# A change to a kernel

A Trainium2 kernel in Tile. Each change is traced through the code before it is run; then its result is given, and at the end why.

## The kernel

This version passes the check below. Parts that the changes do not touch are left out, as marked.

~~~python
from contextlib import ExitStack
import numpy as np
import concourse.bass as bass
import concourse.tile as tile
from concourse import mybir
from concourse._compat import with_exitstack
F32 = mybir.dt.float32
I32 = mybir.dt.int32
AF = mybir.ActivationFunctionType
ALU = mybir.AluOpType
AX = mybir.AxisListType
PSUM = bass.MemoryType.PSUM
DRAM = bass.MemoryType.DRAM
EngineType = mybir.EngineType
ORDERED = {EngineType.PE, EngineType.DVE, EngineType.Activation, EngineType.Pool, EngineType.SP}
P = 128
W = 256
HEADS = 4
DH = 32
NREL = 23
SCALE = DH ** -0.5
NEG = -1.0e30
NPAIR = 16
XC = 131
XW = 272
DEN_LOW, DEN_HIGH = 1.0e-24, 1.0e36
def host_constants():
# ... lines 28 to 41 left out
    hot = np.zeros((HEADS, 32, 64), np.float32)
# ... lines 43 to 53 left out
    for e in range(2):
        keep[:, 6 * e : 6 * e + 6, e, 0] = 1.0
        keep[:, 12:18, e, 0] = 1.0
        keep[:, 18 + e, e, 1] = 1.0
    sel = np.zeros((4, 32, P), np.float32)
    for ch in range(P):
        sel[:, ch % 8, ch] = 1.0
    return {
        "c_ident": ident,
        "c_sel": sel.reshape(P, P),
        "c_gavg": gavg,
        "c_kb": kb.reshape(P, 60),
        "c_flag": flag.reshape(2, 4 * NPAIR, 32),
        "c_hot": hot.reshape(P, 64),
        "c_keep": keep.reshape(P, 4),
    }
class Norms:
    def __init__(self, nc, glob, small, gavg, ns):
        self.nc, self.glob, self.small, self.gavg, self.ns = nc, glob, small, gavg, ns
    def new(self, name, tag):
        return self.glob.tile([P, self.ns * 4, 6], F32, tag=tag, name=name)
    def chunk(self, st, n, t):
        for c in range(t.shape[1] // 2):
            self.nc.vector.bn_stats(
                st[:, n + c, :], t[:, 2 * c : 2 * c + 2, :].rearrange("p a w -> p (a w)")
            )
    def group(self, st, ps_pool, name):
        nc, glob, small, gavg = self.nc, self.glob, self.small, self.gavg
        mv = small.tile([P, 2], F32, tag="mv", name=f"mv_{name}")
        nc.vector.bn_aggr(mv, st.rearrange("p n k -> p (n k)"))
        pm = ps_pool.tile([P, 512], F32, tag="pj", name=f"pm_{name}")
        nc.tensor.matmul(pm[:, 0:1], gavg, mv[:, 0:1], start=True, stop=True)
        mean = glob.tile([P, 1], F32, tag=f"mean_{name}", name=f"mean_{name}")
        nc.vector.tensor_copy(mean, pm[:, 0:1])
        d = small.tile([P, 1], F32, tag="d", name=f"d_{name}")
        nc.vector.tensor_sub(d, mv[:, 0:1], mean)
        q = small.tile([P, 1], F32, tag="q", name=f"q_{name}")
        nc.vector.tensor_mul(q, d, d)
        nc.vector.tensor_add(q, q, mv[:, 1:2])
        pv = ps_pool.tile([P, 512], F32, tag="pj", name=f"pv_{name}")
        nc.tensor.matmul(pv[:, 0:1], gavg, q, start=True, stop=True)
        v = small.tile([P, 1], F32, tag="v", name=f"v_{name}")
        nc.vector.tensor_scalar(v, pv[:, 0:1], 1e-5, None, ALU.add)
        sd = small.tile([P, 1], F32, tag="sd", name=f"sd_{name}")
        nc.scalar.activation(sd, v, AF.Sqrt)
        r0 = small.tile([P, 1], F32, tag="r0", name=f"r0_{name}")
# ... lines 100 to 103 left out
        rstd = glob.tile([P, 1], F32, tag=f"rstd_{name}", name=f"rstd_{name}")
        nc.vector.reciprocal(rstd, r0)
        return mean, rstd
def attention_fast(tc, io, x1_d, norm, st_x, st_y, tags, ends):
    nc = tc.nc
    x = io["x"]
    NB, _, H, _ = x.shape
    NS = H // 8
    NU = 2 * NB * NS
    with ExitStack() as l0:
        cst = l0.enter_context(tc.tile_pool(name="f_cst", bufs=1))
        ps_pj = l0.enter_context(tc.tile_pool(name="f_pj", bufs=4, space=PSUM))
        ps_s = l0.enter_context(tc.tile_pool(name="f_s", bufs=1, space=PSUM))
        def cload(name, src, shape):
            t = cst.tile(shape, F32, tag=f"f_{name}", name=f"f_{name}")
            nc.sync.dma_start(t, src)
            return t
        wqkvT = cload("wqkvT", io["w_qkvT"], [P, 3 * P])
        woT = cload("woT", io["w_outT"], [P, P])
        hot = cload("hot", io["c_hot"], [P, 64])
        keep = cload("keep", io["c_keep"], [P, 4])
        wq_s = cst.tile([P, P], F32, tag="f_wq_s", name="f_wq_s")
        nc.scalar.mul(wq_s, wqkvT[:, 0:P], SCALE)
        wkT = wqkvT[:, P : 2 * P]
        wvT = wqkvT[:, 2 * P : 3 * P]
        xn = [cst.tile([P, 2, 2, XC, 6], F32, tag=f"f_xn{i}", name=f"f_xn{i}") for i in range(2)]
        kt = [
            [cst.tile([P, 2, XC, 6], F32, tag=f"f_kt{r}{i}", name=f"f_kt{r}{i}") for i in range(2)]
            for r in range(2)
        ]
        vt = cst.tile([P, NPAIR, HEADS, 2, 33], F32, tag="f_vt", name="f_vt")
        sc = [ps_s.tile([P, 512], F32, tag=f"s{h}", name=f"f_s{h}") for h in range(HEADS)]
        xq = cst.tile([P, 4, 4, 4, 2 * NPAIR], F32, tag="f_xq", name="f_xq")
        wb = cst.tile([P, 4, 4, HEADS, 32], F32, tag="f_wb", name="f_wb")
        for i in range(2):
            nc.gpsimd.memset(xn[i], 0.0)
            for r in range(2):
                nc.gpsimd.memset(kt[r][i], 0.0)
        nc.gpsimd.memset(vt, 0.0)
        for c in range(2):
            nc.gpsimd.memset(vt[64 * c : 64 * c + 64, :, :, c, 32:33], 1.0)
        nc.gpsimd.memset(wb, 0.0)
        with ExitStack() as setup:
            sp = setup.enter_context(tc.tile_pool(name="f_setup", bufs=6))
            wq_nat = sp.tile([P, P], F32, tag="wq_nat", name="f_wq_nat", bufs=1)
            nc.sync.dma_start(wq_nat, io["w_q"])
            relT = sp.tile([P, 2 * NREL], F32, tag="relT", name="f_relT", bufs=1)
            nc.sync.dma_start(relT, io["relT"])
            g_rel = sp.tile([P, HEADS, 2 * NREL], F32, tag="g_rel", name="f_g_rel", bufs=1)
            for h in range(HEADS):
                pg = ps_pj.tile([P, 512], F32, tag="pj", name=f"f_pg_{h}")
# ... lines 155 to 168 left out
            for s in range(NS):
                t = sp.tile([P, 8, W], F32, tag="sx", name=f"f_sx_0_{s}")
                nc.sync.dma_start(t, x[0, :, 8 * s : 8 * s + 8, :])
                norm.chunk(st_x[0], 4 * s, t)
        rawp = l0.enter_context(tc.tile_pool(name="f_raw", bufs=4))
        x1p = l0.enter_context(tc.tile_pool(name="f_x1", bufs=2))
        wk = l0.enter_context(tc.tile_pool(name="f_wk", bufs=2))
        raws, norms, qs, cfs, pts, ots, rcs, ons, x1s = ({} for _ in range(9))
        def stats_chunk(b, c):
            t = rawp.tile([P, 4, W], F32, tag="sx", name=f"f_sx_{b}_{c}", bufs=2)
            nc.sync.dma_start(t, x[b, :, 4 * c : 4 * c + 4, :])
            norm.chunk(st_x[b], 2 * c, t)
        def load_rows(k):
            b, s = divmod(k, NS)
            t = rawp.tile([P, 10, W], F32, tag="raw", name=f"f_raw_{k}")
            n = min(10, H - 8 * s)
            nc.sync.dma_start(t[:, 0:n, :], x[b, :, 8 * s : 8 * s + n, :])
            raws[k] = t
        def normalise(k):
            b, s = divmod(k, NS)
            if s == 0:
                norms[b] = norm.group(st_x[b], ps_pj, f"x{b}")
                st_y[b] = norm.new(f"st_y{b}", tags[(2 * b + 2) % 3])
                if b + 1 < NB:
                    st_x[b + 1] = norm.new(f"st_x{b + 1}", tags[(2 * b + 1) % 3])
            mean, rstd = norms[b]
            cur, prev = xn[k % 2], xn[(k + 1) % 2]
            cells = cur.rearrange("p r c j i -> p (r c) j i")
            if s == 0:
                nc.gpsimd.memset(cells[:, :, :, 0:1], 0.0)
                lo = 0
            else:
                nc.gpsimd.tensor_copy(
                    cells[:, :, :, 0:2], prev.rearrange("p r c j i -> p (r c) j i")[:, :, :, 4:6]
                )
                lo = 1
            hi = min(10, H - 8 * s) // 2
            rows = raws[k].rearrange("p (i r) (j c) -> p c r j i", r=2, c=2)
            for c in range(2):
                nc.vector.tensor_scalar(
                    cur[:, :, c, 1:129, 1 + lo : 1 + hi], rows[:, c, :, :, lo:hi], mean, rstd,
                    ALU.subtract, ALU.mult,
                )
            if hi < 5:
                nc.gpsimd.memset(cells[:, :, :, 1 + hi : 6], 0.0)
        def by_place(k, columns):
            cells = xn[k % 2].rearrange("p r c j i -> p (r c) j i")[:, :, 1:129, 1:5]
            for t2 in columns:
                nc.gpsimd.tensor_copy(xq[:, t2], cells.rearrange("p a (m b) i -> p b i a m", b=4)[:, t2])
        def old_keys(u):
            k, r = divmod(u, 2)
            if k % NS > 0:
                nc.gpsimd.tensor_copy(kt[r][k % 2][:, :, :, 0:2], kt[r][(k + 1) % 2][:, :, :, 4:6])
        def keys(u):
            k, r = divmod(u, 2)
            s = k % NS
            cur, xt = kt[r][k % 2], xn[k % 2]
            def part(c, lo, hi):
                n = hi - lo
                pk = ps_pj.tile([P, 512], F32, tag="pj", name=f"f_pk_{u}_{c}_{lo}")
                nc.tensor.matmul(
                    pk[:, : n * P], wkT, xt[:, r, c, 1:129, lo:hi], start=True, stop=True
                )
                nc.scalar.copy(
                    cur[:, c, 1:129, lo:hi], pk[:, : n * P].rearrange("p (j i) -> p j i", i=n)
                )
            parts = [(c, 0, 2) for c in range(2)] if s == 0 else []
            return [lambda p=p: part(*p) for p in parts + [(c, 2, 6) for c in range(2)]]
        def queries(u):
            k, r = divmod(u, 2)
            q = wk.tile([P, 2, 512], F32, tag="q", name=f"f_q_{u}")
            qs[u] = q
            def part(c):
                pq = ps_pj.tile([P, 512], F32, tag="pj", name=f"f_pq_{u}_{c}")
                nc.tensor.matmul(
                    pq, wq_s, xn[k % 2][:, r, c, 1:129, 1:5], start=True, stop=True
                )
                nc.scalar.copy(q[:, c, :], pq)
            return [lambda c=c: part(c) for c in range(2)]
        def coefficients(k, t2):
            if t2 == 0:
                cfs[k] = wk.tile([P, 4, NPAIR, 2, 4, 4], F32, tag="cf", name=f"f_cf_{k}")
            cf = cfs[k].rearrange("p a n e b t -> p e b t (a n)")
            bank = []
            def part(t1):
                if t1 == 0:
                    bank.append(ps_pj.tile([P, 512], F32, tag="pj", name=f"f_pa_{k}_{t2}"))
                pa = bank[0]
                nc.tensor.matmul(
                    pa[:, P * t1 : P * t1 + P], wb[:, t2, t1].rearrange("p h x -> p (h x)"),
                    xq[:, t2, t1].rearrange("p a m -> p (a m)"), start=True, stop=True,
                )
                if t1 == 3:
                    by_e = pa.rearrange("p (t m e) -> p e t m", t=4, e=2)
                    nc.scalar.activation(
                        cf[:, 0, t2], by_e[:, 0], AF.Identity, bias=keep[:, 1:2], scale=keep[:, 0:1]
                    )
                    nc.vector.tensor_scalar(
                        cf[:, 1, t2], by_e[:, 1], keep[:, 2:3], keep[:, 3:4], ALU.mult, ALU.add
                    )
            return [lambda t=t: part(t) for t in range(4)]
        def values(u, j):
            k, r = divmod(u, 2)
            xt = xn[k % 2].rearrange("p r c j i -> p r c (j i)")
            bank = []
            def part(n):
                if n == 0:
                    bank.append(ps_pj.tile([P, 512], F32, tag="pj", name=f"f_pv_{u}_{j}"))
                pv = bank[0]
                for c in range(2):
                    o = 48 * (4 * j + n)
                    nc.tensor.matmul(
                        pv[64 * c : 64 * c + 64, P * n : P * n + P], xt[:, r, c, o : o + 64], wvT,
                        start=True, stop=True,
                    )
                if n == 3:
                    for c in range(2):
                        rows = slice(64 * c, 64 * c + 64)
                        (nc.vector.tensor_copy if c else nc.scalar.copy)(
                            vt[rows, 4 * j : 4 * j + 4, :, c, 0:32],
                            pv[rows].rearrange("p (n h d) -> p n h d", n=4, h=HEADS),
                        )
            return [lambda n=n: part(n) for n in range(4)]
        def biases(u):
            k, r = divmod(u, 2)
            for h in range(HEADS):
                rows = slice(32 * h, 32 * h + 32)
                for c in range(2):
                    nc.tensor.matmul(
                        sc[h][64 * c : 64 * c + 64, :], hot[rows, :],
                        cfs[k].rearrange("p a n e b t -> p a (n e b t)")[rows, 2 * r + c],
                        start=True, stop=False, skip_group_check=True,
                    )
        def scores(u, half):
            k, r = divmod(u, 2)
            keys_k = kt[r][k % 2].rearrange("p c j i -> p c (j i)")
            for n in range(8 * half, 8 * half + 8):
                for h in range(HEADS):
                    rows = slice(32 * h, 32 * h + 32)
                    for c in range(2):
                        nc.tensor.matmul(
                            sc[h][64 * c : 64 * c + 64, 32 * n : 32 * n + 32],
                            keys_k[rows, c, 48 * n : 48 * n + 64], qs[u][rows, c, 32 * n : 32 * n + 32],
                            start=False, stop=n == NPAIR - 1, skip_group_check=True,
                        )
            if half:
                pts[u] = wk.tile([P, HEADS, 512], F32, tag="p", name=f"f_p_{u}", bufs=1)
                for h in range(HEADS):
                    nc.scalar.activation(pts[u][:, h], sc[h], AF.Exp)
        def attend(u):
            p = pts.pop(u)
            ons[0] = on = wk.tile([P, 2, NPAIR, 32], F32, tag="on", name=f"f_on_{u}", bufs=1)
            k, r = divmod(u, 2)
            if r == 0:
                rcs[0] = wk.tile([P, 2, NPAIR, 2, 1], F32, tag="rc", name=f"f_rc_{k}")
            for lo, hi in ((0, 6), (6, 11), (11, NPAIR)):
                bank = ps_pj.tile([P, 512], F32, tag="pj", name=f"f_o_{u}_{lo}")
                po = bank[:, 0 : 66 * (hi - lo)].rearrange("p (n c d) -> p n c d", c=2, d=33)
                for n in range(lo, hi):
                    for h in range(HEADS):
                        nc.tensor.matmul(
                            po[32 * h : 32 * h + 32, n - lo], p[:, h, 32 * n : 32 * n + 32],
                            vt[:, n, h], start=True, stop=True,
                        )
                rc = rcs[0][:, r, lo:hi]
                nc.vector.reciprocal(rc, po[:, :, :, 32:33])
                nc.vector.tensor_tensor(
                    on[:, :, lo:hi].rearrange("p c n d -> p n c d"), po[:, :, :, 0:32],
                    rc.to_broadcast([P, hi - lo, 2, 32]), ALU.mult,
                )
        def turn(u):
            k, r = divmod(u, 2)
            on = ons[0]
            for c in range(2):
                ot = wk.tile([P, 512], F32, tag=f"ot{c}", name=f"f_ot_{u}_{c}", bufs=1)
                nc.vector.transpose(ot, on[:, c].rearrange("p n d -> p (n d)"))
                ots[u, c] = ot
            if r == 1:
                flat = rcs[0].rearrange("p a b c d -> p (a b c d)")
                ok = wk.tile([P, 4 * NPAIR], F32, tag="ok", name=f"f_ok_{k}")
                nc.vector.tensor_scalar(ok, flat, 1.0 / DEN_HIGH, None, ALU.is_ge)
                nc.vector.scalar_tensor_tensor(ok, flat, 1.0 / DEN_LOW, ok, ALU.is_le, ALU.mult)
                nc.vector.tensor_reduce(ends[:, k : k + 1], ok, AX.X, ALU.min)
        def project(u):
            k, r = divmod(u, 2)
            b, s = divmod(k, NS)
            x1s[u] = x1 = x1p.tile([P, 4, W], F32, tag="x1", name=f"f_x1_{u}")
            for c in range(2):
                py = ps_pj.tile([P, 512], F32, tag="pj", name=f"f_py_{u}_{c}")
                nc.tensor.matmul(py, woT, ots.pop((u, c)), start=True, stop=True)
                nc.vector.tensor_tensor(
                    x1[:, :, c:W:2], py.rearrange("p (m t) -> p t m", t=4), raws[k][:, r:8:2, c:W:2],
                    ALU.add,
                )
            nc.sync.dma_start(x1_d[b][s][:, r:8:2, :], x1)
            if r == 1:
                del raws[k]
        def result_stats(u):
            k, r = divmod(u, 2)
            norm.chunk(st_y[k // NS], 4 * (k % NS) + 2 * r, x1s.pop(u))
        def emit(parts):
            for f in parts:
                f()
        load_rows(0)
        load_rows(1)
        with tc.manual_schedule(engines=ORDERED):
            normalise(0)
            by_place(0, range(4))
            emit(keys(0) + queries(0))
            for t2 in range(4):
                emit(coefficients(0, t2))
            for u in range(NU + 1):
                k, r = divmod(u, 2)
                b, s = divmod(k, NS)
                if u == NU:
                    project(u - 1)
                    result_stats(u - 1)
                    break
                later, more = u + 1 < NU, k + 1 < NB * NS
                if r == 0:
                    if k + 2 < NB * NS:
                        load_rows(k + 2)
                    if more:
                        normalise(k + 1)
                if more:
                    by_place(k + 1, (2 * r, 2 * r + 1))
                if later:
                    old_keys(u + 1)
                biases(u)
                scores(u, 0)
                for j in range(4):
                    emit(values(u, j))
                scores(u, 1)
                if b + 1 < NB and s + 1 < NS:
                    stats_chunk(b + 1, 2 * s + r)
                    if u < 2:
                        stats_chunk(b + 1, 2 * NS - 2 + u)
                if later:
                    emit(keys(u + 1))
                if u > 0:
                    project(u - 1)
                attend(u)
                if more:
                    emit(coefficients(k + 1, 2 * r) + coefficients(k + 1, 2 * r + 1))
                turn(u)
                if u > 0:
                    result_stats(u - 1)
                if later:
                    emit(queries(u + 1))
                del qs[u]
def convolutions_fast(tc, io, x1_d, norm, st_y, out):
    nc = tc.nc
    NB, _, H, _ = io["x"].shape
    NS = H // 8
    with ExitStack() as l1:
        cst = l1.enter_context(tc.tile_pool(name="f_l1c", bufs=1))
        rawp = l1.enter_context(tc.tile_pool(name="f_raw1", bufs=4))
        tp = l1.enter_context(tc.tile_pool(name="f_t1", bufs=2))
        wk = l1.enter_context(tc.tile_pool(name="f_wk1", bufs=2))
        ps_pj = l1.enter_context(tc.tile_pool(name="f_ps_pj1", bufs=1, space=PSUM))
        ps_a = l1.enter_context(tc.tile_pool(name="f_ps_a", bufs=2, space=PSUM))
        ps_g = l1.enter_context(tc.tile_pool(name="f_ps_g", bufs=1, space=PSUM))
        ps_b = l1.enter_context(tc.tile_pool(name="f_ps_b", bufs=1, space=PSUM))
        w1 = cst.tile([P, 5, P], F32, tag="w1", name="w1")
        nc.sync.dma_start(w1, io["w1T"])
        w3 = cst.tile([P, 3], F32, tag="w3", name="w3")
        nc.sync.dma_start(w3, io["w3"])
        w4 = cst.tile([P, 3, 32], F32, tag="w4", name="w4")
        nc.sync.dma_start(w4, io["w4g"])
        sel = cst.tile([P, P], F32, tag="sel", name="sel")
        nc.sync.dma_start(sel, io["c_sel"])
        w1s = cst.tile([P, 2, P], F32, tag="w1s", name="w1s")
        nc.vector.tensor_add(w1s[:, 0], w1[:, 4], w1[:, 3])
        nc.vector.tensor_add(w1s[:, 1], w1[:, 2], w1[:, 1])
        xn = [cst.tile([P, 12, 260], F32, tag=f"xm{i}", name=f"xm{i}") for i in range(2)]
# ... lines 444 to 446 left out
        def load_rows1(b, s):
            if s == 0:
                pre = rawp.tile([P, 8, W], F32, tag="raw", name=f"raw1_{b}_pre")
                nc.sync.dma_start(pre[:, 5:8, :], x1_d[b][0][:, 0:3, :])
                raws[b, -1] = pre
            t = rawp.tile([P, 8, W], F32, tag="raw", name=f"raw1_{b}_{s}")
            nc.sync.dma_start(t[:, 0:5, :], x1_d[b][s][:, 3:8, :])
            if s + 1 < NS:
                nc.sync.dma_start(t[:, 5:8, :], x1_d[b][s + 1][:, 0:3, :])
            raws[b, s] = t
# ... lines 457 to 473 left out
        def start_strip(k):
            b, s = divmod(k, NS)
            if s == 0:
                norms[b] = norm.group(st_y[b], ps_pj, f"y{b}")
            load_rows1(b, s)
            normalise1(b, s, k, *norms[b])
        start_strip(0)
        for k in range(NB * NS):
            b, s = divmod(k, NS)
            xt = xn[k % 2]
            t1 = tp.tile([P, 10, W], F32, tag="t1", name=f"t1_{k}")
            if s == 0:
                nc.gpsimd.memset(t1[:, 0:1, :], 0.0)
                pa = ps_a.tile([P, 512], F32, tag="a", name=f"a_{k}_first")
# ... lines 488 to 498 left out
            sm = tp.tile([P, 6, W], F32, tag="sm", name=f"sm_{k}")
# ... lines 500 to 507 left out
            p0 = wk.tile([P, 4, W], F32, tag="p0", name=f"p0_{k}")
            p1 = tp.tile([P, 5, W], F32, tag="p1", name=f"p1_{k}")
            def taps(name, out, n, terms):
                pa = ps_a.tile([P, 512], F32, tag="a", name=f"a_{k}_{name}")
                for i, (w, rows) in enumerate(terms):
                    nc.tensor.matmul(
                        pa[:, : n * W], w, rows, start=i == 0, stop=i == len(terms) - 1
                    )
                if out is not None:
                    nc.scalar.copy(out.rearrange("p r w -> p (r w)"), pa[:, : n * W])
                return pa
            def rows(j, n=2):
                return xt[:, j : j + 2 * n - 1 : 2, 2 : 2 + W]
            if s == 0:
# ... lines 522 to 548 left out
            pg = ps_g.tile([P, 512], F32, tag="g", name=f"g_{k}")
# ... lines 550 to 556 left out
            t4 = wk.tile([P, 512], F32, tag="t4", name=f"t4_{k}")
            nc.scalar.copy(t4, pg)
            t3 = wk.tile([P, 8, W], F32, tag="t3", name=f"t3_{k}")
# ... lines 560 to 564 left out
            y = wk.tile([P, 8, W], F32, tag="y", name=f"y_{k}")
            for j in range(4):
                pb = ps_b.tile([P, 512], F32, tag=f"b{j}", name=f"b_{k}_{j}")
# ... lines 568 to 580 left out
def kernel_body(tc, io, out):
    nc = tc.nc
    NB, _, H, _ = io["x"].shape
    NS = H // 8
    with ExitStack() as ctx:
        glob = ctx.enter_context(tc.tile_pool(name="f_glob", bufs=1))
        dram = ctx.enter_context(tc.tile_pool(name="f_dram", bufs=1, space=DRAM))
        small = ctx.enter_context(tc.tile_pool(name="f_small", bufs=4))
        gavg = glob.tile([P, P], F32, tag="f_gavg", name="f_gavg")
        nc.sync.dma_start(gavg, io["c_gavg"])
        x1_d = [
            [dram.tile([P, 8, W], F32, tag=f"f_x1_{b}_{s}", name=f"f_x1_{b}_{s}") for s in range(NS)]
# ... lines 593 to 597 left out
        ends = glob.tile([P, NB * NS], F32, tag="f_ends", name="f_ends")
# ... lines 599 to 604 left out
def in_range(tc, glob, ends):
    nc = tc.nc
    with ExitStack() as ctx:
        sp = ctx.enter_context(tc.tile_pool(name="f_range", bufs=1))
        ps = ctx.enter_context(tc.tile_pool(name="f_range_ps", bufs=1, space=PSUM))
        both = sp.tile([P, 1], F32, tag="both", name="both")
        nc.vector.tensor_reduce(both, ends, AX.X, ALU.min)
        ones = sp.tile([P, 1], F32, tag="ones", name="ones")
        nc.vector.memset(ones, 1.0)
        total = ps.tile([P, 512], F32, tag="total", name="total")
        nc.tensor.matmul(total[0:1, 0:1], both, ones, start=True, stop=True)
        good = glob.tile([1, 1], I32, tag="good", name="good")
# ... lines 617 to 619 left out
def tile_halo_attention_then_conv(ctx: ExitStack, tc: tile.TileContext, io, out):
    nc = tc.nc
    x = io["x"]
    NB, _, H, _ = x.shape
    NS = H // 8
    glob = ctx.enter_context(tc.tile_pool(name="glob", bufs=1))
    dram = ctx.enter_context(tc.tile_pool(name="dram", bufs=1, space=DRAM))
    small = ctx.enter_context(tc.tile_pool(name="small", bufs=4))
    def load(name, src, shape):
        t = glob.tile(shape, F32, tag=name, name=name)
        nc.sync.dma_start(t, src)
        return t
    ident = load("ident", io["c_ident"], [P, P])
    gavg = load("gavg", io["c_gavg"], [P, P])
    x1_d = [
        [dram.tile([P, 8, W], F32, tag=f"x1_{b}_{s}", name=f"x1_{b}_{s}") for s in range(NS)]
        for b in range(NB)
    ]
    def new_stats(name, tag):
        return glob.tile([P, NS * 4, 6], F32, tag=tag, name=name)
    def chunk_stats(st, n, t):
        for c in range(t.shape[1] // 2):
            nc.vector.bn_stats(st[:, n + c, :], t[:, 2 * c : 2 * c + 2, :].rearrange("p a w -> p (a w)"))
    def group_norm(st, ps_pool, name):
        mv = small.tile([P, 2], F32, tag="mv", name=f"mv_{name}")
        nc.vector.bn_aggr(mv, st.rearrange("p n k -> p (n k)"))
        pm = ps_pool.tile([P, 512], F32, tag="pj", name=f"pm_{name}")
        nc.tensor.matmul(pm[:, 0:1], gavg, mv[:, 0:1], start=True, stop=True)
        mean = glob.tile([P, 1], F32, tag=f"mean_{name}", name=f"mean_{name}")
        nc.vector.tensor_copy(mean, pm[:, 0:1])
        d = small.tile([P, 1], F32, tag="d", name=f"d_{name}")
        nc.vector.tensor_sub(d, mv[:, 0:1], mean)
        q = small.tile([P, 1], F32, tag="q", name=f"q_{name}")
        nc.vector.tensor_mul(q, d, d)
        nc.vector.tensor_add(q, q, mv[:, 1:2])
        pv = ps_pool.tile([P, 512], F32, tag="pj", name=f"pv_{name}")
        nc.tensor.matmul(pv[:, 0:1], gavg, q, start=True, stop=True)
        v = small.tile([P, 1], F32, tag="v", name=f"v_{name}")
        nc.vector.tensor_scalar(v, pv[:, 0:1], 1e-5, None, ALU.add)
        sd = small.tile([P, 1], F32, tag="sd", name=f"sd_{name}")
        nc.scalar.activation(sd, v, AF.Sqrt)
        r0 = small.tile([P, 1], F32, tag="r0", name=f"r0_{name}")
# ... lines 662 to 665 left out
        rstd = glob.tile([P, 1], F32, tag=f"rstd_{name}", name=f"rstd_{name}")
# ... lines 667 to 669 left out
    with ExitStack() as l0:
        cst = l0.enter_context(tc.tile_pool(name="l0c", bufs=1))
        ps_pj = l0.enter_context(tc.tile_pool(name="ps_pj", bufs=3, space=PSUM))
        ps_s = l0.enter_context(tc.tile_pool(name="ps_s", bufs=2, space=PSUM))
        ps_t = l0.enter_context(tc.tile_pool(name="ps_t", bufs=1, space=PSUM))
        ps_o = l0.enter_context(tc.tile_pool(name="ps_o", bufs=1, space=PSUM))
        def cload(name, src, shape):
            t = cst.tile(shape, F32, tag=name, name=name)
            nc.sync.dma_start(t, src)
            return t
# ... lines 680 to 682 left out
        wq_s = cst.tile([P, P], F32, tag="wq_s", name="wq_s")
# ... lines 684 to 686 left out
        wb = cst.tile([P, 4, 8, HEADS, 32], F32, tag="wb", name="wb")
        xn = [cst.tile([P, 12, XW], F32, tag=f"xn{i}", name=f"xn{i}") for i in range(2)]
        kt = [cst.tile([P, 4, 6, 130], F32, tag=f"kt{i}", name=f"kt{i}") for i in range(2)]
        qbd = [cst.tile([P, NPAIR, HEADS, 4, 8], F32, tag=f"qbd{i}", name=f"qbd{i}") for i in range(2)]
        abd = cst.tile([P, 4, NPAIR, HEADS, 4, 8], F32, tag="abd", name="abd")
        xu = [cst.tile([P, NPAIR, 6, 10], F32, tag=f"xu{i}", name=f"xu{i}") for i in range(2)]
        pt = [cst.tile([P, 8, 64], F32, tag=f"pt{i}", name=f"pt{i}") for i in range(3)]
        vt = [cst.tile([P, 4, HEADS, 33], F32, tag=f"vt{i}", name=f"vt{i}") for i in range(3)]
# ... lines 695 to 707 left out
        sp = setup.enter_context(tc.tile_pool(name="setup", bufs=1))
        wq_nat = sp.tile([P, P], F32, tag="wq_nat", name="wq_nat")
        nc.sync.dma_start(wq_nat, io["w_q"])
        relT = sp.tile([P, 2 * NREL], F32, tag="relT", name="relT")
        nc.sync.dma_start(relT, io["relT"])
        g_rel = sp.tile([P, HEADS, 2 * NREL], F32, tag="g_rel", name="g_rel")
        for h in range(HEADS):
            pg = ps_pj.tile([P, 512], F32, tag="pj", name=f"pg_{h}")
# ... lines 716 to 730 left out
        for s in range(NS):
            t = sp.tile([P, 8, W], F32, tag="sx", name=f"sx_0_{s}", bufs=6)
# ... lines 733 to 735 left out
        rawp = l0.enter_context(tc.tile_pool(name="raw", bufs=3))
        x1p = l0.enter_context(tc.tile_pool(name="x1", bufs=3))
        wk = l0.enter_context(tc.tile_pool(name="wk", bufs=2))
        def stats_chunk(b, c):
            t = rawp.tile([P, 4, W], F32, tag="sx", name=f"sx_{b}_{c}", bufs=2)
            nc.sync.dma_start(t, x[b, :, 4 * c : 4 * c + 4, :])
            chunk_stats(st_x[b], 2 * c, t)
        raws = {}
        def load_rows(b, s):
            if s == 0:
                pre = rawp.tile([P, 2, W], F32, tag="pre", name=f"raw_{b}_pre", bufs=1)
                nc.sync.dma_start(pre, x[b, :, 0:2, :])
                raws[b, -1] = pre
            t = rawp.tile([P, 8, W], F32, tag="raw", name=f"raw_{b}_{s}")
            n = min(8, H - 8 * s - 2)
            nc.sync.dma_start(t[:, 0:n, :], x[b, :, 8 * s + 2 : 8 * s + 2 + n, :])
            raws[b, s] = t
        def normalise(b, s, k, mean, rstd):
            cur, prev = xn[k % 2], xn[(k + 1) % 2]
            if s == 0:
                nc.gpsimd.memset(cur[:, 0:2, :], 0.0)
                nc.vector.tensor_scalar(
                    cur[:, 2:4, 2 : 2 + W], raws[b, -1], mean, rstd, ALU.subtract, ALU.mult
                )
            else:
                nc.gpsimd.tensor_copy(cur[:, 0:4, 0:260], prev[:, 8:12, 0:260])
            n = min(8, H - 8 * s - 2)
            nc.vector.tensor_scalar(
                cur[:, 4 : 4 + n, 2 : 2 + W], raws[b, s][:, 0:n, :], mean, rstd, ALU.subtract, ALU.mult
            )
            if n < 8:
                nc.gpsimd.memset(cur[:, 4 + n : 12, :], 0.0)
        def keys(b, s, k):
            cur, prev = kt[k % 2], kt[(k + 1) % 2]
            xt = xn[k % 2]
            if s > 0:
                nc.gpsimd.tensor_copy(cur[:, :, 0:2, :], prev[:, :, 4:6, :])
            for ab in range(4):
                r, c = ab // 2, ab % 2
                for lo, hi in ((0, 2), (2, 6)) if s == 0 else ((2, 6),):
                    n = hi - lo
                    pk = ps_pj.tile([P, 512], F32, tag="pj", name=f"pk_{k}_{ab}_{lo}")
                    nc.tensor.matmul(
                        pk[:, : n * P], wkT, xt[:, 2 * lo + r : 2 * hi : 2, 2 + c : 2 + W : 2],
                        start=True, stop=True,
                    )
                    nc.scalar.copy(
                        cur[:, ab, lo:hi, 1:129], pk[:, : n * P].rearrange("p (r c) -> p r c", c=P)
                    )
        def unfold(k, ab):
            r, c = ab // 2, ab % 2
            xv = xn[k % 2].rearrange("p r (k c) -> p k r c", c=16)
            nc.gpsimd.tensor_copy(xu[ab % 2][:, :, :, 0:8], xv[:, 0:NPAIR, r : r + 11 : 2, c : c + 15 : 2])
            nc.gpsimd.tensor_copy(xu[ab % 2][:, :, :, 8:10], xv[:, 1 : NPAIR + 1, r : r + 11 : 2, c : c + 3 : 2])
        def biases(k):
            xv = xn[k % 2].rearrange("p r (k c) -> p r c k", c=16)
            for t1 in range(4):
                pa = ps_pj.tile([P, 512], F32, tag="pj", name=f"pa_{k}_{t1}")
                for v in range(8):
                    col = 2 + 8 * (v // 4) + 2 * (v % 4)
                    c, k0 = col % 16, col // 16
                    nc.tensor.matmul(
                        pa[:, 64 * v : 64 * v + 64],
                        wb[:, t1, v].rearrange("p h r -> p (h r)"),
                        xv[:, 2 + 2 * t1 : 4 + 2 * t1, c : c + 2, k0 : k0 + NPAIR],
                        start=True, stop=True,
                    )
                for h in range(HEADS):
                    nc.scalar.copy(
                        abd[32 * h : 32 * h + 16, :, :, h, t1, :].rearrange("p k n v -> p (k n) v"),
                        pa[32 * h : 32 * h + 16, :].rearrange("p (v m) -> p m v", v=8),
                    )
        def queries(k, ab):
            r, c = ab // 2, ab % 2
            pq = ps_pj.tile([P, 512], F32, tag="pj", name=f"pq_{k}_{ab}")
            nc.tensor.matmul(
                pq, wq_s, xn[k % 2][:, 2 + r : 10 : 2, 2 + c : 2 + W : 2], start=True, stop=True
            )
            for h in range(HEADS):
                nc.scalar.copy(
                    qbd[ab % 2][32 * h : 32 * h + 32, :, h].rearrange("p n t v -> p t n v"),
                    pq[32 * h : 32 * h + 32, :].rearrange("p (t n v) -> p t n v", t=4, v=8),
                )
        def values(i):
            k, g = divmod(i, 8)
            ab, half = divmod(g, 2)
            pv = ps_pj.tile([P, 512], F32, tag="pj", name=f"pv_{i}")
            for j in range(8):
                r0 = 64 * (j % 2)
                nc.tensor.matmul(
                    pv[r0 : r0 + 60, P * (j // 2) : P * (j // 2) + P],
                    xu[ab % 2][:, 8 * half + j].rearrange("p r c -> p (r c)"), wvT, start=True, stop=True,
                )
            for r0 in (0, 64):
                (nc.vector.tensor_copy if r0 else nc.scalar.copy)(
                    vt[i % 3][r0 : r0 + 60, :, :, 0:32],
                    pv[r0 : r0 + 60, :].rearrange("p (j h d) -> p j h d", j=4, h=HEADS),
                )
        def scores(i):
            k, g = divmod(i, 8)
            ab, half = divmod(g, 2)
            ps = ps_s.tile([P, 8, 64], F32, tag="s", name=f"s_{i}")
            for j in range(8):
                c0 = 8 * (8 * half + j)
                dst = ps[:, j, 0:60]
                nc.tensor.matmul(
                    dst, qbd[ab % 2][:, 8 * half + j].rearrange("p h t v -> p (h t v)"),
                    kt[k % 2][:, ab, :, c0 : c0 + 10], start=True, stop=False,
                )
                nc.tensor.matmul(
                    dst, abd[:, ab, 8 * half + j].rearrange("p h t v -> p (h t v)"), kb,
                    start=False, stop=True,
                )
            mx = wk.tile([P, 8, 1], F32, tag="mx", name=f"mx_{i}")
            nc.vector.tensor_reduce(mx, ps[:, :, 0:60], AX.X, ALU.max)
            p = pt[i % 3]
            nc.vector.tensor_tensor(p[:, :, 0:60], ps[:, :, 0:60], mx.to_broadcast([P, 8, 60]), ALU.subtract)
            nc.scalar.activation(p[:, :, 0:60], p[:, :, 0:60], AF.Exp)
        pts = {}
        def transposes(i):
            p = pt[i % 3]
            pp = ps_t.tile([P, 4, P], F32, tag="t", name=f"t_{i}")
            for j in range(4):
                nc.tensor.transpose(pp[:, j, :], p[:, 2 * j : 2 * j + 2, :].rearrange("p a b -> p (a b)"), ident)
            t = wk.tile([P, 4, P], F32, tag="ptT", name=f"ptT_{i}")
            if i % 2:
                nc.scalar.copy(t, pp)
            else:
                nc.vector.tensor_copy(t, pp)
            pts[i] = t
        po = {}
        def attend(i):
            half = i % 2
            if half == 0:
                for par in range(2):
                    po[par] = ps_o.tile([P, 8, 33], F32, tag=f"o{par}", name=f"o_{i}_{par}")
            t = pts.pop(i)
            v = vt[i % 3]
            for j in range(4):
                for par in range(2):
                    r0 = 64 * par
                    for h in range(HEADS):
                        nc.tensor.matmul(
                            po[par][32 * h : 32 * h + 32, 4 * half + j, :],
                            t[r0 : r0 + 60, j, 32 * h : 32 * h + 32],
                            v[r0 : r0 + 60, j, h, :],
                            start=True, stop=True,
                        )
        ots = {}
        def head_outputs(i):
            on = wk.tile([P, 8, 2, 32], F32, tag="on", name=f"on_{i}", bufs=1)
            for par in range(2):
                rc = wk.tile([P, 8, 1], F32, tag="rc", name=f"rc_{i}_{par}")
                nc.vector.reciprocal(rc, po[par][:, :, 32:33])
                nc.vector.tensor_tensor(
                    on[:, :, par, :], po[par][:, :, 0:32], rc.to_broadcast([P, 8, 32]), ALU.mult
                )
            ot = wk.tile([P, 512], F32, tag="ot", name=f"ot_{i}")
            nc.vector.transpose(ot, on.rearrange("p a b d -> p (a b d)"))
            ots[i] = ot
        x1s = {}
        def project(i, b, s):
            k, g = divmod(i, 8)
            ab = g // 2
            r, c = ab // 2, ab % 2
            if c == 0:
                x1s[0] = x1p.tile([P, 4, W], F32, tag="x1", name=f"x1_{k}_{r}")
            x1 = x1s[0]
            ot = ots.pop(i)
            py = ps_pj.tile([P, 512], F32, tag="pj", name=f"py_{i}")
            nc.tensor.matmul(
                py, woT, ot.rearrange("p (n t q) -> p t n q", n=NPAIR, t=4), start=True, stop=True
            )
            pr = py.rearrange("p (t c) -> p t c", t=4)
            above = raws[b, s - 1] if s == 0 else raws[b, s - 1][:, 6:8, :]
            nc.vector.tensor_tensor(x1[:, 0, c:W:2], pr[:, 0, :], above[:, r, c:W:2], ALU.add)
            nc.vector.tensor_tensor(
                x1[:, 1:4, c:W:2], pr[:, 1:4, :], raws[b, s][:, r:6:2, c:W:2], ALU.add
            )
            if c == 1:
                nc.gpsimd.dma_start(x1_d[b][s][:, r:8:2, :], x1)
                chunk_stats(st_y[b], 4 * s + 2 * r, x1)
            if ab == 3:
                del raws[b, s - 1]
        norms = {}
        def prepare(k):
            b, s = divmod(k, NS)
            if s == 0:
                norms[b] = group_norm(st_x[b], ps_pj, f"x{b}")
                st_y[b] = new_stats(f"st_y{b}", f"st{(2 * b + 2) % 3}")
                if b + 1 < NB:
                    st_x[b + 1] = new_stats(f"st_x{b + 1}", f"st{(2 * b + 1) % 3}")
            normalise(b, s, k, *norms[b])
            keys(b, s, k)
# ... lines 930 to 960 left out
    with ExitStack() as l1:
        cst = l1.enter_context(tc.tile_pool(name="l1c", bufs=1))
        rawp = l1.enter_context(tc.tile_pool(name="raw1", bufs=4))
        tp = l1.enter_context(tc.tile_pool(name="t1", bufs=2))
        wk = l1.enter_context(tc.tile_pool(name="wk1", bufs=2))
        ps_pj = l1.enter_context(tc.tile_pool(name="ps_pj1", bufs=1, space=PSUM))
        ps_a = l1.enter_context(tc.tile_pool(name="ps_a", bufs=3, space=PSUM))
        ps_b = l1.enter_context(tc.tile_pool(name="ps_b", bufs=3, space=PSUM))
        w1 = cst.tile([P, 5, P], F32, tag="w1", name="w1")
        nc.sync.dma_start(w1, io["w1T"])
        w3 = cst.tile([P, 3], F32, tag="w3", name="w3")
        nc.sync.dma_start(w3, io["w3"])
        w4 = cst.tile([P, 3, P], F32, tag="w4", name="w4")
        nc.sync.dma_start(w4, io["w4"])
        xn = [cst.tile([P, 12, 260], F32, tag=f"xm{i}", name=f"xm{i}") for i in range(2)]
# ... lines 976 to 978 left out
        def load_rows1(b, s):
            if s == 0:
                pre = rawp.tile([P, 8, W], F32, tag="raw", name=f"raw1_{b}_pre")
                nc.sync.dma_start(pre[:, 5:8, :], x1_d[b][0][:, 0:3, :])
                raws[b, -1] = pre
            t = rawp.tile([P, 8, W], F32, tag="raw", name=f"raw1_{b}_{s}")
            nc.sync.dma_start(t[:, 0:5, :], x1_d[b][s][:, 3:8, :])
            if s + 1 < NS:
                nc.sync.dma_start(t[:, 5:8, :], x1_d[b][s + 1][:, 0:3, :])
            raws[b, s] = t
# ... lines 989 to 1005 left out
        def start_strip(k):
            b, s = divmod(k, NS)
            if s == 0:
                norms[b] = group_norm(st_y[b], ps_pj, f"y{b}")
            load_rows1(b, s)
            normalise1(b, s, k, *norms[b])
        start_strip(0)
        for k in range(NB * NS):
            b, s = divmod(k, NS)
            xt = xn[k % 2]
            t1 = tp.tile([P, 10, W], F32, tag="t1", name=f"t1_{k}")
            if s == 0:
                nc.gpsimd.memset(t1[:, 0:1, :], 0.0)
                pa = ps_a.tile([P, 512], F32, tag="a", name=f"a_{k}_first")
# ... lines 1020 to 1030 left out
            for j in (2, 4, 6, 8):
                n = 1 if j == 8 and s + 1 == NS else 2
                pa = ps_a.tile([P, 512], F32, tag="a", name=f"a_{k}_{j}")
# ... lines 1034 to 1039 left out
            t3 = wk.tile([P, 8, W], F32, tag="t3", name=f"t3_{k}")
# ... lines 1041 to 1045 left out
            y = wk.tile([P, 8, W], F32, tag="y", name=f"y_{k}")
            for j in range(0, 8, 2):
                pb = ps_b.tile([P, 512], F32, tag="b", name=f"b_{k}_{j}")
# ... lines 1049 to 1063 left out
def lay_out(inputs):
# ... lines 1065 to 1070 left out
    return {
# ... lines 1072 to 1075 left out
        "relT": c(np.tile(rel, (HEADS, 1))),
        "w1T": c(np.asarray(inputs["L1_conv_w1"])[:, :, :, 0].transpose(1, 2, 0)),
        "w3": c(np.asarray(inputs["L1_conv_w3"])[:, 0, :, 0]),
        "w4": c(np.tile(w4, (1, 1, P // w4.shape[-1]))),
# ... lines 1080 to 1082 left out
def kernel(**inputs):
# ... lines 1084 to 1087 left out
    io = {
        n: nc.dram_tensor(f"in_{n}", a.shape, mybir.dt.from_np(a.dtype), kind="ExternalInput").ap()
        for n, a in arrays.items()
    }
    out = nc.dram_tensor("out", arrays["x"].shape, F32, kind="ExternalOutput").ap()
# ... lines 1093 to 1097 left out
~~~

## The check

Each version is built for the chip and then run in the instruction-level simulator with its race detector on. The run must end, and the outputs must be finite and agree with the reference within bounds. A version can fail by a data race, a semaphore race, a deadlock, NaN or inf, wrong values, a read of memory that it has not written, or a refusal by the build. The simulator fills memory that was never written with NaN and refuses most reads of bytes that still belong to an earlier tile. Tile gives a tile its slot at its first write; tiles of one tag take their slots in the order in which the code first writes them, while other ready work may be reordered; a deadlock over slots is found when the kernel is built.

## Change 1, to the kernel above

~~~diff
--- before.py
+++ after.py
@@ -66,6 +66,7 @@
         "c_flag": flag.reshape(2, 4 * NPAIR, 32),
         "c_hot": hot.reshape(P, 64),
         "c_keep": keep.reshape(P, 4),
+        "c_head": np.stack([(np.arange(P) // DH % 2 == i) for i in range(2)], 1).astype(np.float32),
     }
 class Norms:
     def __init__(self, nc, glob, small, gavg, ns):
@@ -122,6 +123,7 @@
         woT = cload("woT", io["w_outT"], [P, P])
         hot = cload("hot", io["c_hot"], [P, 64])
         keep = cload("keep", io["c_keep"], [P, 4])
+        head = cload("head", io["c_head"], [P, 2])
         wq_s = cst.tile([P, P], F32, tag="f_wq_s", name="f_wq_s")
         nc.scalar.mul(wq_s, wqkvT[:, 0:P], SCALE)
         wkT = wqkvT[:, P : 2 * P]
@@ -132,7 +134,10 @@
             for r in range(2)
         ]
         vt = cst.tile([P, NPAIR, HEADS, 2, 33], F32, tag="f_vt", name="f_vt")
-        sc = [ps_s.tile([P, 512], F32, tag=f"s{h}", name=f"f_s{h}") for h in range(HEADS)]
+        sc = [
+            [ps_s.tile([P, 8, 2, 32], F32, tag=f"s{g}{i}", name=f"f_s{g}{i}") for i in range(2)]
+            for g in range(2)
+        ]
         xq = cst.tile([P, 4, 4, 4, 2 * NPAIR], F32, tag="f_xq", name="f_xq")
         wb = cst.tile([P, 4, 4, HEADS, 32], F32, tag="f_wb", name="f_wb")
         for i in range(2):
@@ -236,14 +241,18 @@
             return [lambda p=p: part(*p) for p in parts + [(c, 2, 6) for c in range(2)]]
         def queries(u):
             k, r = divmod(u, 2)
-            q = wk.tile([P, 2, 512], F32, tag="q", name=f"f_q_{u}")
+            q = wk.tile([P, 2, NPAIR, 2, 32], F32, tag="q", name=f"f_q_{u}")
             qs[u] = q
             def part(c):
                 pq = ps_pj.tile([P, 512], F32, tag="pj", name=f"f_pq_{u}_{c}")
                 nc.tensor.matmul(
                     pq, wq_s, xn[k % 2][:, r, c, 1:129, 1:5], start=True, stop=True
                 )
-                nc.scalar.copy(q[:, c, :], pq)
+                for i in range(2):
+                    nc.scalar.activation(
+                        q[:, c, :, i], pq.rearrange("p (n x) -> p n x", n=NPAIR), AF.Copy,
+                        scale=head[:, i : i + 1],
+                    )
             return [lambda c=c: part(c) for c in range(2)]
         def coefficients(k, t2):
             if t2 == 0:
@@ -270,51 +279,54 @@
         def values(u, j):
             k, r = divmod(u, 2)
             xt = xn[k % 2].rearrange("p r c j i -> p r c (j i)")
-            bank = []
-            def part(n):
-                if n == 0:
-                    bank.append(ps_pj.tile([P, 512], F32, tag="pj", name=f"f_pv_{u}_{j}"))
-                pv = bank[0]
+            pv = ps_pj.tile([P, 512], F32, tag="pj", name=f"f_pv_{u}_{j}")
+            for n in range(4):
+                o = 48 * (4 * j + n)
                 for c in range(2):
-                    o = 48 * (4 * j + n)
                     nc.tensor.matmul(
                         pv[64 * c : 64 * c + 64, P * n : P * n + P], xt[:, r, c, o : o + 64], wvT,
                         start=True, stop=True,
                     )
-                if n == 3:
-                    for c in range(2):
-                        rows = slice(64 * c, 64 * c + 64)
-                        (nc.vector.tensor_copy if c else nc.scalar.copy)(
-                            vt[rows, 4 * j : 4 * j + 4, :, c, 0:32],
-                            pv[rows].rearrange("p (n h d) -> p n h d", n=4, h=HEADS),
-                        )
-            return [lambda n=n: part(n) for n in range(4)]
-        def biases(u):
+            for c in range(2):
+                rows = slice(64 * c, 64 * c + 64)
+                (nc.vector.tensor_copy if c else nc.scalar.copy)(
+                    vt[rows, 4 * j : 4 * j + 4, :, c, 0:32],
+                    pv[rows].rearrange("p (n h d) -> p n h d", n=4, h=HEADS),
+                )
+        def biases(u, turn):
             k, r = divmod(u, 2)
-            for h in range(HEADS):
-                rows = slice(32 * h, 32 * h + 32)
-                for c in range(2):
-                    nc.tensor.matmul(
-                        sc[h][64 * c : 64 * c + 64, :], hot[rows, :],
-                        cfs[k].rearrange("p a n e b t -> p a (n e b t)")[rows, 2 * r + c],
-                        start=True, stop=False, skip_group_check=True,
-                    )
-        def scores(u, half):
-            k, r = divmod(u, 2)
-            keys_k = kt[r][k % 2].rearrange("p c j i -> p c (j i)")
-            for n in range(8 * half, 8 * half + 8):
-                for h in range(HEADS):
+            for i in range(2):
+                half = (i + turn) % 2
+                for h in (i, i + 2):
                     rows = slice(32 * h, 32 * h + 32)
                     for c in range(2):
                         nc.tensor.matmul(
-                            sc[h][64 * c : 64 * c + 64, 32 * n : 32 * n + 32],
-                            keys_k[rows, c, 48 * n : 48 * n + 64], qs[u][rows, c, 32 * n : 32 * n + 32],
-                            start=False, stop=n == NPAIR - 1, skip_group_check=True,
+                            sc[h // 2][half][64 * c : 64 * c + 64, :, i], hot[rows, :],
+                            cfs[k][rows, 2 * r + c, 8 * half : 8 * half + 8].rearrange(
+                                "p n e b t -> p n (e b t)"
+                            ),
+                            start=turn == 0, stop=False, skip_group_check=True,
                         )
-            if half:
-                pts[u] = wk.tile([P, HEADS, 512], F32, tag="p", name=f"f_p_{u}", bufs=1)
-                for h in range(HEADS):
-                    nc.scalar.activation(pts[u][:, h], sc[h], AF.Exp)
+        def scores(u):
+            k, r = divmod(u, 2)
+            keys_k = kt[r][k % 2].rearrange("p c j i -> p c (j i)")
+            for n in range(NPAIR):
+                for g in range(2):
+                    rows = slice(64 * g, 64 * g + 64)
+                    for c in range(2):
+                        nc.tensor.matmul(
+                            sc[g][n // 8][64 * c : 64 * c + 64, n % 8].rearrange("p i x -> p (i x)"),
+                            keys_k[rows, c, 48 * n : 48 * n + 64],
+                            qs[u][rows, c, n].rearrange("p i x -> p (i x)"),
+                            start=False, stop=n % 8 == 7, skip_group_check=True,
+                        )
+            pts[u] = wk.tile([P, 2, NPAIR, 2, 32], F32, tag="p", name=f"f_p_{u}", bufs=1)
+            for half in range(2):
+                for g in range(2):
+                    nc.scalar.activation(
+                        pts[u][:, g, 8 * half : 8 * half + 8].rearrange("p n i x -> p (n i x)"),
+                        sc[g][half].rearrange("p n i x -> p (n i x)"), AF.Exp,
+                    )
         def attend(u):
             p = pts.pop(u)
             ons[0] = on = wk.tile([P, 2, NPAIR, 32], F32, tag="on", name=f"f_on_{u}", bufs=1)
@@ -327,7 +339,7 @@
                 for n in range(lo, hi):
                     for h in range(HEADS):
                         nc.tensor.matmul(
-                            po[32 * h : 32 * h + 32, n - lo], p[:, h, 32 * n : 32 * n + 32],
+                            po[32 * h : 32 * h + 32, n - lo], p[:, h // 2, n, h % 2],
                             vt[:, n, h], start=True, stop=True,
                         )
                 rc = rcs[0][:, r, lo:hi]
@@ -374,48 +386,43 @@
         with tc.manual_schedule(engines=ORDERED):
             normalise(0)
             by_place(0, range(4))
-            emit(keys(0) + queries(0))
             for t2 in range(4):
                 emit(coefficients(0, t2))
-            for u in range(NU + 1):
+            biases(0, 0)
+            emit(queries(0) + keys(0))
+            for u in range(NU):
                 k, r = divmod(u, 2)
                 b, s = divmod(k, NS)
-                if u == NU:
-                    project(u - 1)
-                    result_stats(u - 1)
-                    break
                 later, more = u + 1 < NU, k + 1 < NB * NS
                 if r == 0:
                     if k + 2 < NB * NS:
                         load_rows(k + 2)
                     if more:
                         normalise(k + 1)
+                elif b + 1 < NB and s + 1 < NS:
+                    for j in (s, NS - 1) if s == 0 else (s,):
+                        stats_chunk(b + 1, 2 * j)
+                        stats_chunk(b + 1, 2 * j + 1)
                 if more:
                     by_place(k + 1, (2 * r, 2 * r + 1))
                 if later:
                     old_keys(u + 1)
-                biases(u)
-                scores(u, 0)
+                biases(u, 1)
+                scores(u)
                 for j in range(4):
-                    emit(values(u, j))
-                scores(u, 1)
-                if b + 1 < NB and s + 1 < NS:
-                    stats_chunk(b + 1, 2 * s + r)
-                    if u < 2:
-                        stats_chunk(b + 1, 2 * NS - 2 + u)
-                if later:
-                    emit(keys(u + 1))
-                if u > 0:
-                    project(u - 1)
-                attend(u)
+                    values(u, j)
                 if more:
                     emit(coefficients(k + 1, 2 * r) + coefficients(k + 1, 2 * r + 1))
+                attend(u)
                 turn(u)
+                if later:
+                    biases(u + 1, 0)
+                    emit(queries(u + 1) + keys(u + 1))
                 if u > 0:
                     result_stats(u - 1)
-                if later:
-                    emit(queries(u + 1))
+                project(u)
                 del qs[u]
+            result_stats(NU - 1)
 def convolutions_fast(tc, io, x1_d, norm, st_y, out):
     nc = tc.nc
     NB, _, H, _ = io["x"].shape
~~~

### Trace

1. Hunks in order.
 - `host_constants` gains `c_head`, [128, 2].
 - `cload("head", ...)` adds tag `f_head`.
 - `sc` goes from four [P, 512] tiles, one per head, to `sc[g][half]`, four [P, 8, 2, 32] tiles.
 - `q` doubles to [P, 2, 16, 2, 32], filled by two masked activations.
 - `values` runs at once rather than as parts.
 - `biases(u, turn)` splits into two passes; `start=turn == 0`.
 - `scores(u)` contracts 64 rows; `pts` is relaid; `attend` indexes it as `p[:, h // 2, n, h % 2]`.
 - The main loop is reordered: `stats_chunk`, `project`, `queries`, `keys` and `coefficients` move.

2. `c_head`. `np.arange(P) // DH % 2 == i` is 1 on rows 0-31 and 64-95 for i=0, and on the rest for i=1. The stack on axis 1 gives [128, 2] float32. Whether the new key reaches `io` depends on `lay_out`, partly left out; `kernel` declares a DRAM tensor for every entry of `arrays`, and `c_keep` comes from the same dictionary.

3. Space. PSUM: 8*2*32 = 512 fp32 = 2 KiB, so `sc` is still four banks, and `f_pj` has four: eight in all. SBUF per partition:
 - `cst`: 1536+512+256+16+8+512+25152+25152+16896+8192+8192 = 86424.
 - `f_raw`: 40960+8192 = 49152; `f_x1`: 8192.
 - `f_wk`: q 16384, cf 16384, p 8192, on 4096, rc 512, ot 4096, ok 512 = 50176.
 - Sum 193944. The statistics tiles are 96*NS bytes each; with NS=32 three come to 9216, and gavg adds 512, for about 203700 plus small tiles. The limit is about 212992. H is not printed, but the growth is 8200 bytes and a square image leaves over 7 KiB.

4. Queries. `pq` is in (j i) order, 512 = 16 pairs of 32, so `"p (n x) -> p n x"` gives [P, 16, 32], matching `q[:, c, :, i]`. Both i are written for both c, so no byte of `q` stays unwritten. Is a [P, 1] scale legal with `AF.Copy`? The Trainium skill (ScalarE: Activation LUTs) says scale may be a per-partition pointer operand, and ScalarE reads PSUM. No bias tile is passed. Legal by what is printed.

5. Scores arithmetic. For g=0, n=0, c=0 the stationary is `keys_k[0:64, 0, 0:64]` and the moving `q[0:64, 0, 0]` flattened to 64 columns. Columns 0-31 (i=0) are zero on rows 32-63, so they hold head 0; columns 32-63 hold head 1. For n=15 the key slice is 720:784, within 786. `kt` was memset and filled, so the zero products meet finite keys. Shapes 64x64 on 64x64 agree with `sc[g][n // 8][..., n % 8]`.

6. Written bits. Turn 0: h=0 writes `sc[0][0][:, :, 0]`, h=2 `sc[1][0][:, :, 0]`, h=1 `sc[0][1][:, :, 1]`, h=3 `sc[1][1][:, :, 1]`, each with `start=True`, once for c=0 (quadrants 0, 1) and once for c=1 (quadrants 2, 3). Does a second start destroy a partial sum? Each bank × quadrant gets exactly one. Turn 1 writes the other i columns with `start=False`: h=0 to `sc[0][1][:, :, 0]`, h=1 to `sc[0][0][:, :, 1]`, and likewise for 2 and 3. The Trainium skill (PSUM — Partial Sum Buffer) states that a start clears the bank over the written quadrants and that a strided output sets bits only on its columns. So turn 1 finds clear bits and overwrites; `scores` then finds all set and adds. Every column gets bias once and score once.

7. Row tiles. The same page says writes from different row tiles into one bank × quadrant may collide. `sc[0][0]` receives h=0 (rows 0-31), h=1 (rows 32-63), then rows 0-63. Between turn 0 and turn 1 lie `emit(queries(u + 1) + keys(u + 1))` and `project(u)`, all 128-row matmuls that occupy every row group; before u=0 the queries and keys do so. Matmuls start and finish in program order, and these take six `pj` tiles or more from four slots, so PE also waits there for ACT's read of a tile whose matmul follows turn 0: the disjoint pair is separated. After turn 1 the h=1 writes to `sc[0][0]` are followed by h=3's, then by `scores` on rows 0-63, which share row group 1 with h=1; h=0's `sc[0][1]` is met only at n=8, again with shared rows. Overlapping rows that write the same output partitions cannot stream side by side. The skill's measured case is two row tiles of one tiling mode; it does not speak of a 32-row tile followed by a 64-row one. A small doubt remains there, on how the detector treats it.

8. Reuse of `sc`. `biases(u+1, 0)` follows the four Exp reads of unit u in code, and the tiles carry that dependency to the PE. Exp covers both halves and both g, and `pts` [P, 2, 16, 2, 32] is written entirely. `attend` picks g = h // 2, i = h % 2, agreeing with step 6.

9. Coefficients. The slice `cfs[k][rows, 2r+c, 8*half : 8*half+8]` flattens to [32, 8, 32], against output [64, 8, 32]. For u=2k+1 the next unit needs `cfs[k+1]`: t2 0 and 1 were made at u=2k, 2 and 3 in this trip before `biases(u + 1, 0)`. At the start all four precede `biases(0, 0)`. Closed by those lines.

10. Statistics coverage. With r=1, s=0 writes chunks of j=0 and j=NS-1; s=1..NS-2 writes j=s. All 2*NS chunks are written by u=2NS-3, and `normalise(NS)` reads them at u=2NS-2. No hole.

11. Slots. `x1` has two: `project(u)` takes that of u-2, whose last reader `result_stats(u-2)` was emitted in trip u-1. `ot` has one buffer: `project(u)` reads before `turn(u+1)` writes. `q` for u+1 takes the slot of u-1, last read in `scores(u-1)`. `raw` holds k to k+2 of four. Each `pj` tile is consumed beside its writes, so every in-order queue waits only on earlier code; no cycle appears. `result_stats(NU - 1)` closes the last unit.

12. Moved reads. `scores(u+1)` needs `old_keys(u+1)`, emitted earlier in the trip, and `keys(u+1)` reads `xn[k%2]` at r=0 and, at r=1, `xn[(k+1)%2]`, normalised at r=0. `normalise(k+1)` overwrites cells last read by `values(2k-1)`, emitted before. `values(u+1)` rewrites `vt` only after `attend(u)`.

13. Weighing. No certain fault was found. The riskiest new access is two row tiles accumulating in one `sc` bank; PE's waits for reused `pj` slots separate the bias passes and shared rows tie biases to scores. The remaining doubts are a PSUM conflict there and the unseen `lay_out`. The forecast is a pass.

Verdict before the run: it passes the check (chance of passing: 72 in 100).

### Result

The version passed the check. It also gave the right result on a Trainium2 chip.

## Why change 1 passed

A near version failed with a data race:

~~~text
PsumBankConflict: PSUM bank conflict (core 0): PE WRITE(f_s01_160) and the earlier PE WRITE(f_s01_160) both use PSUM bank 5, partitions 0-31, and nothing orders them: the earlier instruction is PE instruction #29 and engine PE is only synchronized with PE instructions through #28. PSUM collision: two Tensor Engine matmuls from different row tiles (stationary operands at SBUF partitions 32 and 0, tiling mode 32x64) write the same PSUM bank quadrant (partitions 0-63 and 0-63) without ordering. The PE array runs different row tiles of one tiling mode concurrently; on trn2 this is NRT error 1004 (PSUM_COLLISION) at 4 or more fp32 columns per matmul and silently wrong sums at 1-2 columns.
[cut]
~~~

From that version to this one:

~~~diff
--- before.py
+++ after.py
@@ -294,7 +294,8 @@
                     pv[rows].rearrange("p (n h d) -> p n h d", n=4, h=HEADS),
                 )
-        def biases(u):
+        def biases(u, turn):
             k, r = divmod(u, 2)
-            for i, half in ((1, 1), (0, 0), (0, 1), (1, 0)):
+            for i in range(2):
+                half = (i + turn) % 2
                 for h in (i, i + 2):
                     rows = slice(32 * h, 32 * h + 32)
@@ -305,5 +306,5 @@
                                 "p n e b t -> p n (e b t)"
                             ),
-                            start=True, stop=False, skip_group_check=True,
+                            start=turn == 0, stop=False, skip_group_check=True,
                         )
         def scores(u):
@@ -386,7 +387,8 @@
             normalise(0)
             by_place(0, range(4))
-            emit(keys(0) + queries(0))
             for t2 in range(4):
                 emit(coefficients(0, t2))
+            biases(0, 0)
+            emit(queries(0) + keys(0))
             for u in range(NU):
                 k, r = divmod(u, 2)
@@ -398,12 +400,13 @@
                     if more:
                         normalise(k + 1)
-                elif b + 1 < NB:
-                    stats_chunk(b + 1, 2 * s)
-                    stats_chunk(b + 1, 2 * s + 1)
+                elif b + 1 < NB and s + 1 < NS:
+                    for j in (s, NS - 1) if s == 0 else (s,):
+                        stats_chunk(b + 1, 2 * j)
+                        stats_chunk(b + 1, 2 * j + 1)
                 if more:
                     by_place(k + 1, (2 * r, 2 * r + 1))
                 if later:
                     old_keys(u + 1)
-                biases(u)
+                biases(u, 1)
                 scores(u)
                 for j in range(4):
@@ -414,4 +417,5 @@
                 turn(u)
                 if later:
+                    biases(u + 1, 0)
                     emit(queries(u + 1) + keys(u + 1))
                 if u > 0:
~~~

The riskiest place is each `sc[g][half]` bank, which takes bias matmuls from two heads, that is two stationary row starts. `for i in range(2):` with `half = (i + turn) % 2` gives each bank one head per pass: h=0 writes `sc[0][0]` and h=1 `sc[0][1]` at turn 0, and they swap at turn 1. Between the passes stand `emit(queries(u + 1) + keys(u + 1))` and `project(u)` (before unit 0, `emit(queries(0) + keys(0))`), which take six `pj` tiles or more from four slots, so PE waits there for ACT's read of a tile whose matmul follows the first pass.

The near version ran all four in one call, `for i, half in ((1, 1), (0, 0), (0, 1), (1, 0)):`. There h=1 and then h=0 write `sc[0][1]` with only other 32-row bias matmuls between. The message names that tile, `f_s01_160`, starts 32 and 0, mode 32x64, bank 5, and gives the rule: different row tiles of one tiling mode run concurrently and must not write one bank quadrant unordered. The Trainium skill's PSUM page says the same.

That order also kept `start=True` on both heads of a bank. By the PSUM page a second start clears bits, not data, so bias placed by the first head would be overwritten by the scores; `start=turn == 0` leaves one start per bank and quadrant. That second fault is not run.

The trace in hindsight. The forecast was right. Steps 6 and 7 decided it: one start per bank and quadrant, then PE's waits for reused `pj` slots between the two bias passes, which is what the near version lacks. Recounted, step 3's sums hold: 86424 for `cst`, 193944 for the four pools. Step 5's slice 720:784 within 786 and step 10's coverage hold too.

Step 7's open doubt, a 32-row tile followed by a 64-row one, is settled for the checker by the pass; the message limits the rule to "one tiling mode". The chip run gave the right result. Step 2 left `lay_out` open and step 3 assumed H; the pass closes both.

To carry over. When a change lets matmuls with stationaries at different 32-row starts write one PSUM bank, list per bank quadrant the order of row tiles and starts, and check that a PE wait that covers the earlier write, or an explicit drain, separates different row tiles of one tiling mode and that no later write there starts while a sum there is still to be added to.
